# Relational graph convolution, gating, int8 linear layer, GCN and routed experts

A Trainium2 kernel in Tile, and a series of changes to it. Each change is traced through the code, then its result is given.

The kernel normalizes 625 rows in five tiles `X[t]` and counts edges per relation, source and destination by accumulating indirect DMAs into the DRAM tile `table`. For each column half `h` it forms the `root` and `rel_w` products on the tensor engine and adds the normalized aggregations into `X[t]`; a tanh gate, an int8 linear layer and a graph convolution over the summed counts follow. The last part routes every token to two of eight experts: zeros and then indirect scatters fill `xs`, each expert stores its rows in `eo`, and indirect gathers fetch them back to be added into `X[t]`. Pools of rotating slots hold weights, work tiles and PSUM results. The framework derives the waits from the tracked accesses of each tile; `after` adds dependencies by hand, and `declare_no_dep` removes those between scatters that touch different rows.

## The inputs

The reference program's inputs, by name, type and shape:

~~~text
x: float32 [625, 1024]
src: int32 [20625]
dst: int32 [20625]
edge_type_8: int32 [20625]
L0_gnn_weight: float32 [8, 1024, 1024]
L0_gnn_root: float32 [1024, 1024]
L0_gnn_bias: float32 [1024]
L0_gnn_w_gate: float32 [2048, 1024]
L0_gnn_b_gate: float32 [1024]
L0_ffn_weight_int8: int8 [1024, 1024]
L0_ffn_weight_scale: float32 [1024, 1]
L0_ffn_bias: float32 [1024]
L1_gnn_W: float32 [1024, 1024]
L1_gnn_b: float32 [1024]
L1_ffn_router_w: float32 [1024, 8]
L1_ffn_w1: float32 [8, 1024, 256]
L1_ffn_b1: float32 [8, 256]
L1_ffn_w2: float32 [8, 256, 1024]
L1_ffn_b2: float32 [8, 1024]
L1_ffn_sw1: float32 [1024, 256]
L1_ffn_sb1: float32 [256]
L1_ffn_sw2: float32 [256, 1024]
L1_ffn_sb2: float32 [1024]
~~~

## The kernel

This version passes the check below.

~~~python
from contextlib import ExitStack
import concourse.bass as bass
import concourse.tile as tile
from concourse import mybir
from concourse.masks import make_identity
from concourse._compat import with_exitstack
F32 = mybir.dt.float32
BF16 = mybir.dt.bfloat16
I32 = mybir.dt.int32
I8 = mybir.dt.int8
AF = mybir.ActivationFunctionType
ALU = mybir.AluOpType
AX = mybir.AxisListType
PSUM = bass.MemoryType.PSUM
DRAM = bass.MemoryType.DRAM
N = 625
D = 1024
P = 125
NT = N // P
KD = D // 128
HC = 512
R = 8
E = 20625
ET = E // P
EG = 3
EB = 33
BEFORE = 1024.0
NE = 8
F = 256
CAP = 196
CP = CAP // 2
EPS = 1e-5
MAGIC = 12582912.0
NN = N * N
ZC = 509
COLS = 48 * ZC
@with_exitstack
def gnn_ffn_kernel(
    ctx: ExitStack,
    tc: tile.TileContext,
    x: bass.AP,
    src: bass.AP,
    dst: bass.AP,
    etype: bass.AP,
    rel_w: bass.AP,
    root: bass.AP,
    rel_b: bass.AP,
    w_gate: bass.AP,
    b_gate: bass.AP,
    q_wT: bass.AP,
    q_scale: bass.AP,
    q_bias: bass.AP,
    gcn_wT: bass.AP,
    gcn_b: bass.AP,
    router_w: bass.AP,
    w1: bass.AP,
    b1: bass.AP,
    w2: bass.AP,
    b2: bass.AP,
    sw1: bass.AP,
    sb1: bass.AP,
    sw2: bass.AP,
    sb2: bass.AP,
    out: bass.AP,
):
    nc = tc.nc
    const = ctx.enter_context(tc.tile_pool(name="const", bufs=1))
    keep = ctx.enter_context(tc.tile_pool(name="keep", bufs=1))
    small = ctx.enter_context(tc.tile_pool(name="small", bufs=4))
    rows = ctx.enter_context(tc.tile_pool(name="rows", bufs=1))
    dram = ctx.enter_context(tc.tile_pool(name="dram", bufs=1, space=DRAM))
    ps_mm = ctx.enter_context(tc.tile_pool(name="ps_mm", bufs=4, space=PSUM))
    ps_tr = ctx.enter_context(tc.tile_pool(name="ps_tr", bufs=2, space=PSUM))
    ps_sm = ctx.enter_context(tc.tile_pool(name="ps_sm", bufs=2, space=PSUM))
    wts = ctx.enter_context(tc.tile_pool(name="wts", bufs=4))
    def after(d, earlier):
        for e in earlier:
            tc.add_manual_dep(
                d.ins,
                e.ins.name,
                mybir.DependencyInfo(mybir.DependencyClass.Sync, mybir.DependencyReason.DATA),
                reason="memory that indices choose",
            )
    def mm_tile():
        return ps_mm.tile([128, HC], F32, tag="mm", name="mm")
    def row_tile(pool, v, n, tag):
        t = pool.tile([n, v.shape[0]], F32, tag=tag, name=tag)
        nc.sync.dma_start(t, bass.AP(tensor=v.tensor, offset=v.offset, ap=[[0, n], [1, v.shape[0]]]))
        return t
    def w_chunk(pool, w, k0, c0, nk=4, cols=HC):
        t = pool.tile([128, nk, cols], F32, tag="w", name="w")
        nc.sync.dma_start(
            t, w[k0 * 128 : (k0 + nk) * 128, c0 : c0 + cols].rearrange("(k p) n -> p k n", p=128)
        )
        return t
    def rsqrt(y, v, shape):
        s = small.tile(shape, F32, tag="rq_s", name="rq_s")
        nc.scalar.activation(s, v, AF.Sqrt)
        y0 = small.tile(shape, F32, tag="rq_y", name="rq_y")
        nc.vector.reciprocal(y0, s)
        t = small.tile(shape, F32, tag="rq_t", name="rq_t")
        nc.vector.tensor_mul(t, v, y0)
        nc.vector.tensor_mul(t, t, y0)
        nc.vector.tensor_scalar(t, t, -0.5, 1.5, op0=ALU.mult, op1=ALU.add)
        nc.vector.tensor_mul(y, y0, t)
    def ln_stats(mean_rstd, v):
        st = small.tile([P, 2, 6], F32, tag="ln_st", name="ln_st")
        for c in range(2):
            nc.vector.bn_stats(st[:, c, :], v[:, c * HC : (c + 1) * HC])
        mv = small.tile([P, 2], F32, tag="ln_mv", name="ln_mv")
        nc.vector.bn_aggr(mv, st.rearrange("p a b -> p (a b)"))
        nc.vector.tensor_copy(mean_rstd[:, 0:1], mv[:, 0:1])
        ve = small.tile([P, 1], F32, tag="ln_ve", name="ln_ve")
        nc.vector.tensor_scalar_add(ve, mv[:, 1:2], EPS)
        rsqrt(mean_rstd[:, 1:2], ve, [P, 1])
    def ln_apply(o, v, mean_rstd):
        nc.vector.tensor_scalar(
            o, v, mean_rstd[:, 0:1], mean_rstd[:, 1:2], op0=ALU.subtract, op1=ALU.mult
        )
    def layernorm(o, v):
        mr = small.tile([P, 2], F32, tag="ln_mr", name="ln_mr")
        ln_stats(mr, v)
        ln_apply(o, v, mr)
    def transposed(oT, c0, v, n, evacuate=None):
        for g in range(KD // 4):
            ps = ps_tr.tile([128, 4, 128], F32, tag="tr", name="tr")
            for k in range(4):
                f = (4 * g + k) * 128
                nc.tensor.transpose(ps[:, k, :n], v[:, f : f + 128], ident[:n, :n])
            o = oT[:, 4 * g : 4 * g + 4, c0 : c0 + n]
            if evacuate is None:
                nc.scalar.copy(o, ps[:, :, :n])
            else:
                evacuate(o, ps[:, :, :n])
    ident = const.tile([128, 128], F32, name="ident")
    make_identity(nc, ident)
    ones = const.tile([P, P], F32, name="ones")
    nc.vector.memset(ones, 1.0)
    tri = const.tile([P, P], F32, name="tri")
    nc.gpsimd.affine_select(
        tri, ones, pattern=[[1, P]], compare_op=ALU.is_gt, fill=0.0, base=0, channel_multiplier=-1
    )
    xT = keep.tile([128, KD, N], F32, name="xT")
    X = [keep.tile([P, D], F32, name=f"X{t}") for t in range(NT)]
    mr0 = [keep.tile([P, 2], F32, name=f"mr{t}") for t in range(NT)]
    rc = keep.tile([P, R, NT], F32, name="rc")
    btot = keep.tile([P, NT, N], F32, name="btot")
    table = dram.tile([128 * COLS, 1], F32, name="table")
    xs = dram.tile([NE * CAP + 2 * N, D], F32, name="xs")
    eo = dram.tile([NE * CAP, D], F32, name="eo")
    edges = ctx.enter_context(ExitStack())
    ep = edges.enter_context(tc.tile_pool(name="ep", bufs=1))
    ew = edges.enter_context(tc.tile_pool(name="ew", bufs=2))
    raw = ep.tile([P, 3, ET], I32, name="raw")
    for i, v in enumerate((src, dst, etype)):
        nc.scalar.dma_start(raw[:, i, :], v.rearrange("(p t) -> p t", p=P))
    for t in range(NT):
        nc.sync.dma_start(X[t], x[t * P : (t + 1) * P, :])
        ln_stats(mr0[t], X[t])
        ln_apply(X[t], X[t], mr0[t])
        transposed(xT, t * P, X[t], P)
    zero = ep.tile([128, ZC], F32, name="zero")
    nc.gpsimd.memset(zero, 0.0)
    table_rows = table.rearrange("(p c z) o -> p c (z o)", p=128, z=ZC)
    group = [
        nc.scalar.dma_start(
            table_rows[:, c : c + 12, :], zero[:, None, :].to_broadcast([128, 12, ZC])
        )
        for c in range(0, 48, 12)
    ]
    fl = ep.tile([P, 3, ET], F32, name="fl")
    nc.vector.tensor_copy(fl, raw)
    key = ep.tile([P, ET], F32, name="key")
    nc.vector.scalar_tensor_tensor(
        key, fl[:, 0, :], float(N), fl[:, 1, :], op0=ALU.mult, op1=ALU.add
    )
    nc.vector.scalar_tensor_tensor(
        key, fl[:, 2, :], float(NN), key, op0=ALU.mult, op1=ALU.add
    )
    spare = ep.tile([P, EB // EG, EG], F32, name="spare")
    nc.gpsimd.iota(
        spare,
        pattern=[[0, EB // EG], [P, EG]],
        base=0,
        channel_multiplier=1,
        allow_small_or_imprecise_dtypes=True,
    )
    nc.vector.tensor_scalar_add(spare, spare, float(R * NN))
    spare = spare.rearrange("p a b -> p (a b)")
    one_row = ep.tile([P, EG * P], F32, name="one_row")
    nc.gpsimd.memset(one_row, 1.0)
    wm = ep.tile([P, EG, EG * P], F32, name="wm")
    for j in range(EG):
        nc.gpsimd.affine_select(
            wm[:, j, :],
            one_row,
            pattern=[[1, EG * P]],
            compare_op=ALU.is_ge,
            fill=BEFORE,
            base=-P * j,
            channel_multiplier=-1,
        )
    hits = ep.tile([P, ET], F32, name="hits")
    idx = ep.tile([P, ET], I32, name="idx")
    for b in range(ET // EB):
        for g in range(b * EB // EG, (b + 1) * EB // EG):
            ps = ps_tr.tile([128, 4, 128], F32, tag="tr", name="tr")
            kr = ps.rearrange("p a b -> p (a b)")[:P, : EG * P]
            for j in range(EG):
                c = g * EG + j
                nc.tensor.transpose(
                    kr[:, j * P : (j + 1) * P], key[:, c : c + 1].to_broadcast([P, P]), ident[:P, :P]
                )
            for j in range(EG):
                c = g * EG + j
                junk = ew.tile([P, EG * P], F32, tag="junk", name="junk")
                nc.vector.scalar_tensor_tensor(
                    junk,
                    kr,
                    key[:, c : c + 1],
                    wm[:, j, :],
                    op0=ALU.is_equal,
                    op1=ALU.mult,
                    accum_out=hits[:, c : c + 1],
                )
        s = slice(b * EB, (b + 1) * EB)
        first = ew.tile([P, EB], F32, tag="first", name="first")
        nc.vector.tensor_scalar(first, hits[:, s], BEFORE - 0.5, None, op0=ALU.is_lt)
        dd = ew.tile([P, EB], F32, tag="dd", name="dd")
        nc.vector.tensor_sub(dd, key[:, s], spare)
        nc.vector.tensor_mul(dd, dd, first)
        nc.vector.tensor_add(idx[:, s], dd, spare)
        for g in range(b * EB // EG, (b + 1) * EB // EG):
            sent = []
            for j in range(EG):
                c = g * EG + j
                d = nc.gpsimd.indirect_dma_start(
                    out=table,
                    out_offset=bass.IndirectOffsetOnAxis(ap=idx[:, c : c + 1], axis=0),
                    in_=hits[:, c : c + 1],
                    in_offset=None,
                    compute_op=ALU.add,
                )
                for other in sent:
                    tc.declare_no_dep(d.ins, other.ins, reason="keys of a group differ")
                after(d, group)
                sent.append(d)
            group = sent
    rel_b_row = row_tile(rows, rel_b, P, "row")
    with tc.tile_pool(name="yp", bufs=1) as yp, tc.tile_pool(name="bp", bufs=7) as bp:
        counts = table[: R * NN, :].rearrange("(r s d) o -> r s (d o)", r=R, s=N)
        def product(w, h, done):
            ch = [w_chunk(wts, w, 4 * i, h * HC) for i in range(2)]
            for t in range(NT):
                ps = mm_tile()
                for k in range(KD):
                    nc.tensor.matmul(
                        ps[:P, :],
                        xT[:, k, t * P : (t + 1) * P],
                        ch[k // 4][:, k % 4, :],
                        start=(k == 0),
                        stop=(k == KD - 1),
                    )
                done(t, ps[:P, :])
        for h in range(2):
            hs = slice(h * HC, (h + 1) * HC)
            y = yp.tile([P, R, NT, HC], F32, tag="y", name="y")
            def root_done(t, ps):
                nc.vector.tensor_add(X[t][:, hs], ps, rel_b_row[:, hs])
            product(root, h, root_done)
            for r in range(R):
                product(rel_w[r], h, lambda t, ps: nc.scalar.copy(y[:, r, t, :], ps))
            for r in range(R):
                bt = []
                for k in range(NT):
                    b = bp.tile([P, N], F32, tag="b", name="b")
                    after(nc.sync.dma_start(b, counts[r, k * P : (k + 1) * P, :]), group)
                    bt.append(b)
                    if h == 0:
                        if r == 0:
                            nc.gpsimd.tensor_copy(btot[:, k, :], b)
                        else:
                            nc.gpsimd.tensor_add(btot[:, k, :], btot[:, k, :], b)
                for t in range(NT):
                    ps = mm_tile()
                    if h == 0:
                        cn = ps_sm.tile([128, 128], F32, tag="sm", name="cn")
                    for k in range(NT):
                        a = bt[k][:, t * P : (t + 1) * P]
                        nc.tensor.matmul(
                            ps[:P, :], a, y[:, r, k, :], start=(k == 0), stop=(k == NT - 1)
                        )
                        if h == 0:
                            nc.tensor.matmul(
                                cn[:P, :1], a, ones[:, :1], start=(k == 0), stop=(k == NT - 1)
                            )
                    if h == 0:
                        c1 = small.tile([P, 1], F32, tag="c1", name="c1")
                        nc.vector.tensor_scalar_max(c1, cn[:P, :1], 1.0)
                        nc.vector.reciprocal(rc[:, r, t : t + 1], c1)
                    nc.vector.scalar_tensor_tensor(
                        X[t][:, hs],
                        ps[:P, :],
                        rc[:, r, t : t + 1],
                        X[t][:, hs],
                        op0=ALU.mult,
                        op1=ALU.add,
                    )
    edges.close()
    late = ctx.enter_context(tc.tile_pool(name="late", bufs=4))
    work = ctx.enter_context(tc.tile_pool(name="work", bufs=2))
    with tc.tile_pool(name="gp", bufs=1) as gp:
        b_gate_row = row_tile(work, b_gate, P, "row")
        uT = gp.tile([128, KD, N], F32, name="uT")
        th, sm = [], []
        for t in range(NT):
            transposed(uT, t * P, X[t], P)
            sm.append(gp.tile([P, D], F32, name=f"sm{t}"))
            nc.sync.dma_start(sm[t], x[t * P : (t + 1) * P, :])
            xn = work.tile([P, D], F32, tag="xn", name="xn")
            ln_apply(xn, sm[t], mr0[t])
            th.append(gp.tile([P, D], F32, name=f"th{t}"))
            nc.scalar.activation(th[t], X[t], AF.Tanh)
            nc.vector.tensor_sub(th[t], th[t], xn)
            nc.gpsimd.tensor_add(sm[t], sm[t], xn)
        for h in range(2):
            hs = slice(h * HC, (h + 1) * HC)
            ch = [w_chunk(wts if h == 0 else late, w_gate, 4 * i, h * HC) for i in (2, 3, 0, 1)]
            for t in range(NT):
                ts = slice(t * P, (t + 1) * P)
                ps = mm_tile()
                for k in range(2 * KD):
                    lhs = xT if k < KD else uT
                    nc.tensor.matmul(
                        ps[:P, :],
                        lhs[:, k % KD, ts],
                        ch[k // 4][:, k % 4, :],
                        start=(k == 0),
                        stop=(k == 2 * KD - 1),
                    )
                z = work.tile([P, HC], F32, tag="z", name="z")
                nc.vector.tensor_add(z, ps[:P, :], b_gate_row[:, hs])
                nc.vector.tensor_mul(z, z, th[t][:, hs])
                nc.vector.tensor_add(X[t][:, hs], z, sm[t][:, hs])
    with tc.tile_pool(name="qp", bufs=1) as qp:
        q_scale_row = row_tile(work, q_scale, P, "row")
        q_bias_row = row_tile(work, q_bias, P, "row")
        w32 = qp.tile([128, KD, D // 4], I32, name="w32")
        nc.sync.dma_start(w32, q_wT.rearrange("(k p) n -> p k n", p=128))
        w8 = w32.rearrange("p k n -> p (k n)").bitcast(I8).rearrange("p (k n) -> p k n", k=KD)
        wb = qp.tile([128, KD, D], BF16, name="wb")
        for k in range(KD):
            nc.gpsimd.tensor_copy(wb[:, k, :], w8[:, k, :])
        am = qp.tile([P, NT], F32, name="am")
        xq = []
        for t in range(NT):
            xq.append(qp.tile([P, D], F32, name=f"xq{t}"))
            layernorm(xq[t], X[t])
            nc.vector.tensor_reduce(
                am[:, t : t + 1], xq[t], AX.X, ALU.max, apply_absolute_value=True
            )
            nc.gpsimd.tensor_add(X[t], X[t], q_bias_row)
        am1 = small.tile([P, 1], F32, tag="am1", name="am1")
        nc.vector.tensor_reduce(am1, am, AX.X, ALU.max)
        ps = ps_sm.tile([128, 128], F32, tag="sm", name="amT")
        nc.tensor.transpose(ps[:P, :P], am1.to_broadcast([P, P]), ident[:P, :P])
        xs_scale = small.tile([P, 1], F32, tag="xs_scale", name="xs_scale")
        nc.vector.tensor_reduce(xs_scale, ps[:P, :P], AX.X, ALU.max)
        nc.vector.tensor_scalar(
            xs_scale, xs_scale, 1.0 / 127.0, EPS, op0=ALU.mult, op1=ALU.max
        )
        inv = small.tile([P, 1], F32, tag="inv", name="inv")
        nc.vector.reciprocal(inv, xs_scale)
        qT = qp.tile([128, KD, N], BF16, name="qT")
        def unround(o, ps):
            nc.vector.tensor_scalar_add(o, ps, -MAGIC)
        for t in range(NT):
            nc.vector.tensor_scalar(xq[t], xq[t], inv, 127.0, op0=ALU.mult, op1=ALU.min)
            nc.vector.tensor_scalar(xq[t], xq[t], -128.0, MAGIC, op0=ALU.max, op1=ALU.add)
            transposed(qT, t * P, xq[t], P, unround)
        for t in range(NT):
            for h in range(2):
                hs = slice(h * HC, (h + 1) * HC)
                ps = mm_tile()
                for k in range(KD):
                    nc.tensor.matmul(
                        ps[:P, :],
                        qT[:, k, t * P : (t + 1) * P],
                        wb[:, k, hs],
                        start=(k == 0),
                        stop=(k == KD - 1),
                    )
                z = work.tile([P, HC], F32, tag="z", name="z")
                nc.vector.scalar_tensor_tensor(
                    z, ps[:P, :], xs_scale, q_scale_row[:, hs], op0=ALU.mult, op1=ALU.mult
                )
                nc.vector.tensor_add(X[t][:, hs], X[t][:, hs], z)
    with tc.tile_pool(name="cp", bufs=1) as cp:
        gcn_b_row = row_tile(work, gcn_b, P, "row")
        deg = cp.tile([P, NT], F32, name="deg")
        nc.vector.tensor_reduce(deg, btot, AX.X, ALU.add)
        nc.vector.tensor_scalar_add(deg, deg, 1.0)
        dis = cp.tile([P, NT], F32, name="dis")
        rsqrt(dis, deg, [P, NT])
        aT = cp.tile([P, NT, N], F32, name="aT")
        for k in range(NT):
            nc.vector.tensor_add(
                btot[:, k, k * P : (k + 1) * P], btot[:, k, k * P : (k + 1) * P], ident[:P, :P]
            )
            for j0, j1 in ((0, 4), (4, NT)):
                ps = ps_tr.tile([128, 4, 128], F32, tag="tr", name="tr")
                for j in range(j0, j1):
                    nc.tensor.transpose(
                        ps[:P, j - j0, :P], btot[:, k, j * P : (j + 1) * P], ident[:P, :P]
                    )
                nc.scalar.copy(aT[:, j0:j1, k * P : (k + 1) * P], ps[:P, : j1 - j0, :P])
        for t in range(NT):
            xn = work.tile([P, D], F32, tag="xn", name="xn")
            layernorm(xn, X[t])
            transposed(xT, t * P, xn, P)
        y = cp.tile([P, NT, D], F32, name="hcol")
        for h in range(2):
            hs = slice(h * HC, (h + 1) * HC)
            ch = [w_chunk(wts, gcn_wT, 4 * i, h * HC) for i in range(2)]
            for t in range(NT):
                ps = mm_tile()
                for k in range(KD):
                    nc.tensor.matmul(
                        ps[:P, :],
                        xT[:, k, t * P : (t + 1) * P],
                        ch[k // 4][:, k % 4, :],
                        start=(k == 0),
                        stop=(k == KD - 1),
                    )
                z = work.tile([P, HC], F32, tag="z", name="z")
                nc.vector.tensor_add(z, ps[:P, :], gcn_b_row[:, hs])
                nc.scalar.mul(y[:, t, hs], z, dis[:, t : t + 1])
        for t in range(NT):
            for h in range(2):
                hs = slice(h * HC, (h + 1) * HC)
                ps = mm_tile()
                for k in range(NT):
                    nc.tensor.matmul(
                        ps[:P, :],
                        aT[:, k, t * P : (t + 1) * P],
                        y[:, k, hs],
                        start=(k == 0),
                        stop=(k == NT - 1),
                    )
                nc.vector.scalar_tensor_tensor(
                    X[t][:, hs],
                    ps[:P, :],
                    dis[:, t : t + 1],
                    X[t][:, hs],
                    op0=ALU.mult,
                    op1=ALU.add,
                )
    mp = ctx.enter_context(tc.tile_pool(name="mp", bufs=1))
    scoped = ctx.enter_context(ExitStack())
    sp = scoped.enter_context(tc.tile_pool(name="sp", bufs=1))
    zrow = sp.tile([CP, D], F32, name="zrow")
    nc.gpsimd.memset(zrow, 0.0)
    xs_rows = xs[: NE * CAP, :].rearrange("(c p) f -> p c f", p=CP)
    cleared = [
        nc.scalar.dma_start(
            xs_rows[:, c : c + 4, :], zrow[:, None, :].to_broadcast([CP, 4, D])
        )
        for c in range(0, 2 * NE, 4)
    ]
    rw = mp.tile([128, KD, NE], F32, name="rw")
    nc.scalar.dma_start(rw, router_w.rearrange("(k p) e -> p k e", p=128))
    b1_sb = mp.tile([128, NE, 2], F32, name="b1_sb")
    nc.scalar.dma_start(b1_sb, b1)
    sb1_sb = mp.tile([128, 2], F32, name="sb1_sb")
    nc.scalar.dma_start(sb1_sb, sb1)
    sb2_row = row_tile(work, sb2, P, "row")
    io8 = mp.tile([P, NT, NE], F32, name="io8")
    nc.gpsimd.iota(
        io8,
        pattern=[[0, NT], [1, NE]],
        base=-NE,
        channel_multiplier=0,
        allow_small_or_imprecise_dtypes=True,
    )
    unkept = mp.tile([P, 2, NT], F32, name="unkept")
    nc.gpsimd.iota(
        unkept,
        pattern=[[N, 2], [P, NT]],
        base=NE * CAP,
        channel_multiplier=1,
        allow_small_or_imprecise_dtypes=True,
    )
    xn5 = []
    ps_lg = ps_sm.tile([128, 128], F32, tag="sm", name="lg")
    for t in range(NT):
        xn5.append(sp.tile([P, D], F32, name=f"xn5_{t}"))
        layernorm(xn5[t], X[t])
        transposed(xT, t * P, xn5[t], P)
        for k in range(KD):
            nc.tensor.matmul(
                ps_lg[:P, t * NE : (t + 1) * NE],
                xT[:, k, t * P : (t + 1) * P],
                rw[:, k, :],
                start=(k == 0),
                stop=(k == KD - 1),
            )
    S3 = [P, NT, NE]
    def tile3(name):
        return mp.tile(S3, F32, name=name)
    def tile2(name):
        return mp.tile([P, NT], F32, name=name)
    def wide(v):
        return v[:, :, None].to_broadcast(S3)
    gates = tile3("gates")
    nc.vector.tensor_copy(gates.rearrange("p t e -> p (t e)"), ps_lg[:P, : NT * NE])
    red = tile2("red")
    nc.vector.tensor_reduce(red, gates, AX.X, ALU.max)
    nc.vector.tensor_sub(gates, gates, wide(red))
    nc.scalar.activation(gates, gates, AF.Exp)
    nc.vector.tensor_reduce(red, gates, AX.X, ALU.add)
    nc.vector.reciprocal(red, red)
    nc.vector.tensor_mul(gates, gates, wide(red))
    masks = mp.tile([P, NT, 2, NE], F32, name="masks")
    best = [tile2("best0"), tile2("best1")]
    def argmax_mask(i, v):
        top = tile2(f"top{i}")
        nc.vector.tensor_reduce(top, v, AX.X, ALU.max)
        eq = tile3(f"eq{i}")
        nc.vector.tensor_tensor(eq, v, wide(top), ALU.is_equal)
        nc.vector.tensor_mul(eq, eq, io8)
        nc.vector.tensor_reduce(best[i], eq, AX.X, ALU.min)
        nc.vector.tensor_tensor(masks[:, :, i, :], io8, wide(best[i]), ALU.is_equal)
    argmax_mask(0, gates)
    rest = tile3("rest")
    nc.vector.tensor_scalar(rest, masks[:, :, 0, :], -1.0, 1.0, op0=ALU.mult, op1=ALU.add)
    nc.vector.tensor_mul(rest, rest, gates)
    argmax_mask(1, rest)
    ps = ps_sm.tile([128, 128], F32, tag="sm", name="pos")
    pos_ps = ps[:P, : (NT + 1) * 2 * NE].rearrange("p (t c) -> p t c", t=NT + 1)
    mflat = masks.rearrange("p t i e -> p t (i e)")
    for t in range(NT + 1):
        for j in range(t):
            nc.tensor.matmul(
                pos_ps[:, t, :], ones, mflat[:, j, :], start=(j == 0), stop=(t == NT and j == t - 1)
            )
        if t < NT:
            nc.tensor.matmul(pos_ps[:, t, :], tri, mflat[:, t, :], start=(t == 0), stop=True)
    pos = mp.tile([P, NT + 1, 2, NE], F32, name="posn")
    nc.vector.tensor_copy(pos.rearrange("p t i e -> p t (i e)"), pos_ps)
    taken = mp.tile([P, 1, NE], F32, name="taken")
    nc.vector.tensor_scalar_min(taken, pos[:, NT:, 0, :], float(CAP))
    nc.vector.tensor_add(pos[:, :NT, 1, :], pos[:, :NT, 1, :], taken.to_broadcast(S3))
    gv = []
    slot = mp.tile([P, 2, NT], F32, name="slot")
    dest = mp.tile([P, 2, NT], F32, name="dest")
    for i in range(2):
        mc = tile3(f"mc{i}")
        nc.vector.tensor_scalar(mc, pos[:, :NT, i, :], float(CAP), None, op0=ALU.is_lt)
        nc.vector.tensor_mul(mc, mc, masks[:, :, i, :])
        tmp = tile3(f"tmp{i}")
        g = tile2(f"g{i}")
        nc.vector.tensor_mul(tmp, gates, mc)
        nc.vector.tensor_reduce(g, tmp, AX.X, ALU.add)
        gv.append(g)
        loc = tile2(f"loc{i}")
        tmp2 = tile3(f"tmpl{i}")
        nc.vector.tensor_mul(tmp2, pos[:, :NT, i, :], mc)
        nc.vector.tensor_reduce(loc, tmp2, AX.X, ALU.add)
        kept = tile2(f"kept{i}")
        nc.vector.tensor_reduce(kept, mc, AX.X, ALU.add)
        at = tile2(f"at{i}")
        nc.vector.tensor_scalar(at, best[i], float(NE), float(CAP), op0=ALU.add, op1=ALU.mult)
        nc.vector.tensor_add(slot[:, i, :], at, loc)
        nc.vector.tensor_sub(at, slot[:, i, :], unkept[:, i, :])
        nc.vector.tensor_mul(at, at, kept)
        nc.vector.tensor_add(dest[:, i, :], at, unkept[:, i, :])
    slot_i = mp.tile([P, 2, NT], I32, name="slot_i")
    nc.vector.tensor_copy(slot_i, slot)
    dest_i = mp.tile([P, 2, NT], I32, name="dest_i")
    nc.vector.tensor_copy(dest_i, dest)
    den = tile2("den")
    nc.vector.tensor_add(den, gv[0], gv[1])
    nc.vector.tensor_scalar_max(den, den, 1.1920928955078125e-07)
    nc.vector.reciprocal(den, den)
    for i in range(2):
        nc.vector.tensor_mul(gv[i], gv[i], den)
    sent = []
    for i in range(2):
        for t in range(NT):
            d = nc.gpsimd.indirect_dma_start(
                out=xs,
                out_offset=bass.IndirectOffsetOnAxis(ap=dest_i[:, i, t : t + 1], axis=0),
                in_=xn5[t],
                in_offset=None,
            )
            for other in sent:
                tc.declare_no_dep(d.ins, other.ins, reason="every token has rows of its own")
            after(d, cleared)
            sent.append(d)
    hT = sp.tile([128, 2, N], F32, name="hT")
    w = w_chunk(late, sw1, 0, 0, nk=KD, cols=F)
    for f in range(2):
        for c0, c1 in ((0, 3 * P), (3 * P, N)):
            ps = mm_tile()
            for k in range(KD):
                nc.tensor.matmul(
                    ps[:, : c1 - c0],
                    w[:, k, f * 128 : (f + 1) * 128],
                    xT[:, k, c0:c1],
                    start=(k == 0),
                    stop=(k == KD - 1),
                )
            nc.scalar.activation(
                hT[:, f, c0:c1], ps[:, : c1 - c0], AF.Silu, bias=sb1_sb[:, f : f + 1]
            )
    w = w_chunk(late, sw2, 0, 0, nk=2, cols=D)
    for t in range(NT):
        for h in range(2):
            hs = slice(h * HC, (h + 1) * HC)
            ps = mm_tile()
            for f in range(2):
                nc.tensor.matmul(
                    ps[:P, :],
                    hT[:, f, t * P : (t + 1) * P],
                    w[:, f, hs],
                    start=(f == 0),
                    stop=(f == 1),
                )
            z = work.tile([P, HC], F32, tag="z", name="z")
            nc.vector.tensor_add(z, ps[:P, :], sb2_row[:, hs])
            nc.vector.scalar_tensor_tensor(
                X[t][:, hs], z, 0.1, X[t][:, hs], op0=ALU.mult, op1=ALU.add
            )
    scoped.close()
    with tc.tile_pool(name="xp", bufs=2) as xp:
        for e in range(NE):
            xe = xp.tile([CP, 2, D], F32, tag="xe", name="xe")
            after(nc.sync.dma_start(xe, xs_rows[:, 2 * e : 2 * e + 2, :]), sent)
            b2_row = xp.tile([CP, D], F32, tag="b2", name="b2")
            nc.sync.dma_start(
                b2_row, bass.AP(tensor=b2.tensor, offset=b2.offset + e * D, ap=[[0, CP], [1, D]])
            )
            wa = w_chunk(wts, w1[e], 0, 0, nk=KD, cols=F)
            wz = w_chunk(late, w2[e], 0, 0, nk=2, cols=D)
            xeT = xp.tile([128, KD, CAP], F32, tag="xeT", name="xeT")
            for j in range(2):
                transposed(xeT, j * CP, xe[:, j, :], CP)
            he = xp.tile([128, 2, CAP], F32, tag="he", name="he")
            for f in range(2):
                ps = mm_tile()
                for k in range(KD):
                    nc.tensor.matmul(
                        ps[:, :CAP],
                        wa[:, k, f * 128 : (f + 1) * 128],
                        xeT[:, k, :],
                        start=(k == 0),
                        stop=(k == KD - 1),
                    )
                nc.scalar.activation(
                    he[:, f, :], ps[:, :CAP], AF.Silu, bias=b1_sb[:, e, f : f + 1]
                )
            ye = xp.tile([CP, 2, D], F32, tag="ye", name="ye")
            for j in range(2):
                for h in range(2):
                    hs = slice(h * HC, (h + 1) * HC)
                    ps = mm_tile()
                    for f in range(2):
                        nc.tensor.matmul(
                            ps[:CP, :],
                            he[:, f, j * CP : (j + 1) * CP],
                            wz[:, f, hs],
                            start=(f == 0),
                            stop=(f == 1),
                        )
                    nc.vector.tensor_add(ye[:, j, hs], ps[:CP, :], b2_row[:, hs])
            nc.sync.dma_start(
                eo[e * CAP : (e + 1) * CAP, :].rearrange("(j p) f -> p j f", p=CP), ye
            )
        for t in range(NT):
            for i in range(2):
                r = work.tile([P, D], F32, tag="xn", name="r")
                nc.gpsimd.indirect_dma_start(
                    out=r,
                    out_offset=None,
                    in_=eo,
                    in_offset=bass.IndirectOffsetOnAxis(ap=slot_i[:, i, t : t + 1], axis=0),
                )
                nc.vector.scalar_tensor_tensor(
                    X[t], r, gv[i][:, t : t + 1], X[t], op0=ALU.mult, op1=ALU.add
                )
            nc.sync.dma_start(out[t * P : (t + 1) * P, :], X[t])
_INS = [
    "x", "src", "dst", "edge_type_8", "L0_gnn_weight", "L0_gnn_root", "L0_gnn_bias",
    "L0_gnn_w_gate", "L0_gnn_b_gate", "L0_ffn_weight_int8", "L0_ffn_weight_scale", "L0_ffn_bias",
    "L1_gnn_W", "L1_gnn_b", "L1_ffn_router_w", "L1_ffn_w1", "L1_ffn_b1", "L1_ffn_w2", "L1_ffn_b2",
    "L1_ffn_sw1", "L1_ffn_sb1", "L1_ffn_sw2", "L1_ffn_sb2",
]
_LAYOUT = {
    "L0_ffn_weight_int8": lambda a: a.T.copy().view("int32"),
    "L0_ffn_weight_scale": lambda a: a.reshape(-1),
    "L1_gnn_W": lambda a: a.T,
    "L1_ffn_b1": lambda a: a.reshape(NE, 2, 128).transpose(2, 0, 1),
    "L1_ffn_sb1": lambda a: a.reshape(2, 128).T,
}
_OUTS = [((N, D), "float32")]
def kernel(**inputs):
    import numpy as _np
    import concourse.bacc as _bacc
    import concourse.tile as _tile
    from concourse import mybir as _mybir
    from concourse.bass_utils import run_bass_kernel_spmd as _run
    nc = _bacc.Bacc("TRN2", target_bir_lowering=False, num_devices=1)
    arrays, args = {}, []
    for name in _INS:
        a = _np.asarray(inputs[name])
        a = _np.ascontiguousarray(_LAYOUT.get(name, lambda v: v)(a))
        arrays[f"in_{name}_dram"] = a
        args.append(nc.dram_tensor(f"in_{name}_dram", a.shape, _mybir.dt.from_np(a.dtype), kind="ExternalInput").ap())
    for i, (shape, dtype) in enumerate(_OUTS):
        dt = _mybir.dt.from_np(_np.dtype(dtype))
        args.append(nc.dram_tensor(f"out_{i}_dram", shape, dt, kind="ExternalOutput").ap())
    with _tile.TileContext(nc) as tc:
        gnn_ffn_kernel(tc, *args)
    r = _run(nc, [arrays], core_ids=[0])
    got = tuple(r.results[0][f"out_{i}_dram"] for i in range(len(_OUTS)))
    return got[0]
~~~

## The check

Each version is built for the chip and then run in the instruction-level simulator with its race detector on. The run must end, and the outputs must be finite and agree with the reference within bounds. A version can fail by a data race (a PSUM bank conflict among them), a semaphore race, a deadlock, NaN or inf, wrong values, a read of memory that it has not written, or a refusal by the build. The simulator fills memory that was never written with NaN and refuses most reads of bytes that still belong to an earlier tile. Tile gives a tile its slot at its first write; tiles of one tag take their slots in the order in which the code first writes them, while other ready work may be reordered; a deadlock over slots is found when the kernel is built.

## Change 1, to the kernel above

~~~diff
--- before.py
+++ after.py
@@ -262,14 +262,19 @@
                         stop=(k == KD - 1),
                     )
                 done(t, ps[:P, :])
+        def product_root(h):
+            hs = slice(h * HC, (h + 1) * HC)
+            product(
+                root, h, lambda t, ps: nc.vector.tensor_add(X[t][:, hs], ps, rel_b_row[:, hs])
+            )
         for h in range(2):
             hs = slice(h * HC, (h + 1) * HC)
             y = yp.tile([P, R, NT, HC], F32, tag="y", name="y")
-            def root_done(t, ps):
-                nc.vector.tensor_add(X[t][:, hs], ps, rel_b_row[:, hs])
-            product(root, h, root_done)
             for r in range(R):
                 product(rel_w[r], h, lambda t, ps: nc.scalar.copy(y[:, r, t, :], ps))
+            if h == 0:
+                product_root(0)
+                product_root(1)
             for r in range(R):
                 bt = []
                 for k in range(NT):
@@ -676,9 +681,10 @@
             nc.sync.dma_start(
                 eo[e * CAP : (e + 1) * CAP, :].rearrange("(j p) f -> p j f", p=CP), ye
             )
+    with tc.tile_pool(name="fin", bufs=8) as fin:
         for t in range(NT):
             for i in range(2):
-                r = work.tile([P, D], F32, tag="xn", name="r")
+                r = fin.tile([P, D], F32, tag="r", name="r")
                 nc.gpsimd.indirect_dma_start(
                     out=r,
                     out_offset=None,
~~~

The change computes both halves of the `root` product at `h == 0`, after the `rel_w` products, and takes the final `r` tiles from a new eight-slot `fin` pool opened after `xp` closes. Two things are to be checked: whether each half of `X[t]` holds its root result before any aggregation adds to it, and whether `fin` takes only space that `xp` tiles have released.

`product` calls `done` at once for each of five `t`. So `product_root(0)` writes columns 0:512 of every `X[t]` and `product_root(1)` columns 512:1024, each with its own `hs`. The earlier readers of `X[t]`, `ln_stats`, `ln_apply` and the transposes into `xT`, precede both calls and are tracked as write-after-read; the `rel_w` products do not write `X[t]`. Aggregation at `h == 0` touches columns 0:512 alone and follows both calls. At `h == 1` it finds columns 512:1024 as `product_root(1)` left them. Each half holds its root result first.

`fin` takes 8 × 4096 B = 32 KiB per partition. `xp` held 2 × (8192 + 4096 + 6272 + 1568 + 8192) B, or 55.3 KiB, and closes before `fin` opens, so the room exists. The first write of a slot is the gather into `r`; it waits for the release of the `xp` tiles in those bytes, and a release follows every accessor, the store of `ye` included. The ninth and tenth `r` wait for the vector reads of the first two.

Verdict: it passes the check.

Result: the version passed the check.

## Change 2, to the kernel above

This one passes the check and is taken as given; a later change starts from it.

~~~diff
--- before.py
+++ after.py
@@ -345,9 +345,8 @@
     with tc.tile_pool(name="qp", bufs=1) as qp:
         q_scale_row = row_tile(work, q_scale, P, "row")
         q_bias_row = row_tile(work, q_bias, P, "row")
-        w32 = qp.tile([128, KD, D // 4], I32, name="w32")
-        nc.sync.dma_start(w32, q_wT.rearrange("(k p) n -> p k n", p=128))
-        w8 = w32.rearrange("p k n -> p (k n)").bitcast(I8).rearrange("p (k n) -> p k n", k=KD)
+        w8 = qp.tile([128, KD, D], I8, name="w8")
+        nc.sync.dma_start(w8, q_wT.rearrange("(k p) n -> p k n", p=128))
         wb = qp.tile([128, KD, D], BF16, name="wb")
         for k in range(KD):
             nc.gpsimd.tensor_copy(wb[:, k, :], w8[:, k, :])
@@ -595,7 +594,6 @@
             )
             for other in sent:
                 tc.declare_no_dep(d.ins, other.ins, reason="every token has rows of its own")
-            after(d, cleared)
             sent.append(d)
     hT = sp.tile([128, 2, N], F32, name="hT")
     w = w_chunk(late, sw1, 0, 0, nk=KD, cols=F)
@@ -635,7 +633,7 @@
     with tc.tile_pool(name="xp", bufs=2) as xp:
         for e in range(NE):
             xe = xp.tile([CP, 2, D], F32, tag="xe", name="xe")
-            after(nc.sync.dma_start(xe, xs_rows[:, 2 * e : 2 * e + 2, :]), sent)
+            nc.sync.dma_start(xe, xs_rows[:, 2 * e : 2 * e + 2, :])
             b2_row = xp.tile([CP, D], F32, tag="b2", name="b2")
             nc.sync.dma_start(
                 b2_row, bass.AP(tensor=b2.tensor, offset=b2.offset + e * D, ap=[[0, CP], [1, D]])
@@ -696,7 +694,7 @@
     "L1_ffn_sw1", "L1_ffn_sb1", "L1_ffn_sw2", "L1_ffn_sb2",
 ]
 _LAYOUT = {
-    "L0_ffn_weight_int8": lambda a: a.T.copy().view("int32"),
+    "L0_ffn_weight_int8": lambda a: a.T,
     "L0_ffn_weight_scale": lambda a: a.reshape(-1),
     "L1_gnn_W": lambda a: a.T,
     "L1_ffn_b1": lambda a: a.reshape(NE, 2, 128).transpose(2, 0, 1),
~~~

## Change 3, on top of change 2

~~~diff
--- before.py
+++ after.py
@@ -594,6 +594,7 @@
             )
             for other in sent:
                 tc.declare_no_dep(d.ins, other.ins, reason="every token has rows of its own")
+            after(d, cleared)
             sent.append(d)
     hT = sp.tile([128, 2, N], F32, name="hT")
     w = w_chunk(late, sw1, 0, 0, nk=KD, cols=F)
@@ -633,7 +634,7 @@
     with tc.tile_pool(name="xp", bufs=2) as xp:
         for e in range(NE):
             xe = xp.tile([CP, 2, D], F32, tag="xe", name="xe")
-            nc.sync.dma_start(xe, xs_rows[:, 2 * e : 2 * e + 2, :])
+            after(nc.sync.dma_start(xe, xs_rows[:, 2 * e : 2 * e + 2, :]), sent)
             b2_row = xp.tile([CP, D], F32, tag="b2", name="b2")
             nc.sync.dma_start(
                 b2_row, bass.AP(tensor=b2.tensor, offset=b2.offset + e * D, ap=[[0, CP], [1, D]])
~~~

The change puts back `after(d, cleared)` on each scatter into `xs` and `after(..., sent)` on each `xe` load, leaving the int8 load of `w8` in place. Two things are to be checked: whether every scatter is ordered after the zeroing writes and before every `xe` load, and whether the DMA into `w8` and its `gpsimd` copy into `wb` preserve the int8 weights.

`cleared` holds four DMAs of 4 × 98 = 392 rows, together rows 0 to 1567 of `xs`. Each of the ten scatters passes through `after(d, cleared)`, which adds a dependency of class `Sync` on all four. Each of the eight `xe` loads gets the same on the ten members of `sent`. The pairs that `declare_no_dep` exempts share no row: kept tokens have distinct slots, and `unkept` gives every other token a row `1568 + 625 * i + 125 * t + p` of its own, at most 2817. So zeros, scatters and loads follow one another.

The host passes `a.T` as contiguous int8, 1024 bytes a row. `"(k p) n -> p k n"` places row `k * 128 + p` in `w8[p, k, :]`, 8 KiB per partition, with int8 at both ends of the DMA. `nc.gpsimd.tensor_copy(wb[:, k, :], w8[:, k, :])` reads the tile after the load has landed, by the tracked read-after-write. Integers from -128 to 127 are exact in bfloat16, so the weights are preserved.

Verdict: it passes the check.

Result: the version passed the check.

## Change 4, on top of change 1

~~~diff
--- before.py
+++ after.py
@@ -270,11 +270,11 @@
         for h in range(2):
             hs = slice(h * HC, (h + 1) * HC)
             y = yp.tile([P, R, NT, HC], F32, tag="y", name="y")
+            def root_done(t, ps):
+                nc.vector.tensor_add(X[t][:, hs], ps, rel_b_row[:, hs])
+            product(root, h, root_done)
             for r in range(R):
                 product(rel_w[r], h, lambda t, ps: nc.scalar.copy(y[:, r, t, :], ps))
-            if h == 0:
-                product_root(0)
-                product_root(1)
             for r in range(R):
                 bt = []
                 for k in range(NT):
~~~

The change moves the `root` product back to the start of each `h` pass through `root_done`, leaving `product_root` uncalled and the `fin` pool in place. Two things are to be checked: whether `root_done` writes each `hs` half of `X[t]` before that half's aggregation reads it, and whether the eight `r` slots of `fin` fit and reuse only bytes that `xp` has released.

In each `h` pass `product(root, h, root_done)` runs five times through `nc.vector.tensor_add(X[t][:, hs], ps, rel_b_row[:, hs])`, and `hs` is the slice of the current pass because `product` calls `done` immediately. The aggregation's `scalar_tensor_tensor` on the same `X[t][:, hs]` stands later in that pass, so it is a tracked reader of the result. The pass `h == 0` writes columns 0:512 of `X[t]` only, and `h == 1` overwrites 512:1024, whose last earlier users are `ln_apply` and the transposes into `xT`; that write-after-read is tracked too. `product_root` emits nothing, since no line calls it.

The eight slots of `fin` are 4096 B each, 32 KiB per partition. `xp` occupied 2 × 28320 B = 55.3 KiB and is closed by then, so they fit. A slot is taken at the gather into `r`, which waits until the `xp` tiles lying there are released, after their last reads by matmuls, vector adds and the `ye` stores. With ten gathers, the ninth and tenth also wait for the `scalar_tensor_tensor` reads of the first two.

Verdict: it passes the check.

Result: the version passed the check.

## Change 5, on top of change 1

~~~diff
--- before.py
+++ after.py
@@ -681,10 +681,9 @@
             nc.sync.dma_start(
                 eo[e * CAP : (e + 1) * CAP, :].rearrange("(j p) f -> p j f", p=CP), ye
             )
-    with tc.tile_pool(name="fin", bufs=8) as fin:
         for t in range(NT):
             for i in range(2):
-                r = fin.tile([P, D], F32, tag="r", name="r")
+                r = work.tile([P, D], F32, tag="xn", name="r")
                 nc.gpsimd.indirect_dma_start(
                     out=r,
                     out_offset=None,
~~~

The change returns the final gather to the `xn` slots of `work`, inside the `xp` scope, and keeps both `product_root` calls at `h == 0`. Two things are to be checked: whether each gather into `r` waits for the last reader of its `xn` slot, and whether `product_root(1)` writes the second half of `X[t]` after its earlier readers and before that half's aggregation.

`work` has `bufs=2`, and its tag `xn` has served ten tiles before the gather: five in the gate loop and five before the graph convolution. The last two are read by the tensor-engine transposes into `xT`; their slots are released after those reads, so the first two `r` wait for them. The third `r` needs the slot of the first, which is free when its `scalar_tensor_tensor` into `X[t]` is done. That instruction needs only its own, earlier gather, `gv[i]` and `X[t]`, so no circle of waits arises. All of these tiles are `[P, D]` in F32, 4096 B per partition.

`product_root(1)` writes columns 512:1024 of `X[t]` while `h == 0`. The previous readers are `ln_stats`, `ln_apply` and the transposes into `xT`, earlier in the code and tracked as write-after-read. The aggregation of `h == 0` adds to columns 0:512 and never touches the second half. Aggregation of that half starts at `h == 1` and reads `X[t][:, hs]` as a tracked successor of `product_root(1)`, with no write between the two.

Verdict: it passes the check.

Result: the version passed the check.

## Change 6, to the kernel above

~~~diff
--- before.py
+++ after.py
@@ -631,11 +631,10 @@
             nc.vector.scalar_tensor_tensor(
                 X[t][:, hs], z, 0.1, X[t][:, hs], op0=ALU.mult, op1=ALU.add
             )
-    scoped.close()
     with tc.tile_pool(name="xp", bufs=2) as xp:
         for e in range(NE):
             xe = xp.tile([CP, 2, D], F32, tag="xe", name="xe")
-            after(nc.sync.dma_start(xe, xs_rows[:, 2 * e : 2 * e + 2, :]), sent)
+            nc.sync.dma_start(xe, xs_rows[:, 2 * e : 2 * e + 2, :])
             b2_row = xp.tile([CP, D], F32, tag="b2", name="b2")
             nc.sync.dma_start(
                 b2_row, bass.AP(tensor=b2.tensor, offset=b2.offset + e * D, ap=[[0, CP], [1, D]])
~~~

The change removes `scoped.close()`, so `sp` stays open during the expert loop, and drops the manual dependency of the `xe` loads on `sent`. Two things are to be checked: whether `xp` fits in SBUF beside `sp` and the other open pools, and whether each `xe` load is ordered after every scatter in `sent` that can write its rows of `xs`.

`xp` has two slots for each of five tags: `xe` 8192 B, `b2` 4096 B, `xeT` 8 × 196 × 4 = 6272 B, `he` 1568 B and `ye` 8192 B. That makes 2 × 28320 B, or 55.3 KiB per partition. Without `scoped.close()`, `sp` keeps `zrow`, five `xn5` tiles and `hT`, 28.9 KiB. Beside it stay `keep` with 52.1 KiB (`xT`, `X`, `btot`), `wts` and `late` with 32 KiB each, `work` with 20 KiB, and `const`, `small`, `rows` and `mp` with 10.5 KiB together.

The sum is 175.5 KiB. The Trainium skill's page on SBUF gives about 208 KiB usable per partition, so less than 33 KiB is free when `with tc.tile_pool(name="xp", bufs=2) as xp:` asks for 55.3 KiB. The pool cannot be placed.

The `xe` loads now rest on the tracked accesses of `xs` alone, but that question is not reached: the build stops at `xp`, and nothing is simulated.

Verdict: the build refuses it.

Result: the version was refused by the build.

~~~text
ValueError: Not enough space for pool "xp" with 55.3125 kb per partition, max_allocated=0 in MemoryType.SB. There was 32.34375 kb per partition left
  Pool allocated at kernel.py:634
  line 722, in kernel: gnn_ffn_kernel(tc, *args)
~~~

## Change 7, to the kernel above

~~~diff
--- before.py
+++ after.py
@@ -595,7 +595,6 @@
             )
             for other in sent:
                 tc.declare_no_dep(d.ins, other.ins, reason="every token has rows of its own")
-            after(d, cleared)
             sent.append(d)
     hT = sp.tile([128, 2, N], F32, name="hT")
     w = w_chunk(late, sw1, 0, 0, nk=KD, cols=F)
~~~

The change removes `after(d, cleared)` from the scatters into `xs` and keeps the dependency of the `xe` loads on `sent`. Two things are to be checked: whether every scatter in `sent` is ordered after all the zeroing DMAs in `cleared` that cover its rows, and whether each `xe` load finds the rows of `xs` that no token fills already zeroed.

`cleared` is four DMAs on the scalar queue, at `c` = 0, 4, 8 and 12, each writing 4 × 98 rows through `xs_rows`, a view of rows 0 to 1567 of `xs`. A scatter declares `out=xs`, the whole tile of 2818 rows, so its write overlaps all four and the access history yields write-after-write dependencies. `declare_no_dep` takes pairs of scatters only and leaves the zeroing DMAs alone. The Trainium skill's page on DMA says that a semaphore wait happens on the issuing sequencer before dispatch. Scatters behind a waiting one on the gpsimd queue therefore also start after the zeros have landed.

Rows that no token fills are written by `cleared` alone, because dropped tokens go to the rows from 1568 up that `unkept` names. Each `xe` load carries `after(..., sent)` and so follows all ten scatters, which themselves follow the zeros; its own read of `xs_rows` overlaps the zeroing writes as well. Every one of the 196 rows per expert is thus written, as a token or as zeros, when it is loaded.

Verdict: it passes the check.

Result: the version passed the check.

## Change 8, on top of change 4

~~~diff
--- before.py
+++ after.py
@@ -681,10 +681,9 @@
             nc.sync.dma_start(
                 eo[e * CAP : (e + 1) * CAP, :].rearrange("(j p) f -> p j f", p=CP), ye
             )
-    with tc.tile_pool(name="fin", bufs=8) as fin:
         for t in range(NT):
             for i in range(2):
-                r = fin.tile([P, D], F32, tag="r", name="r")
+                r = work.tile([P, D], F32, tag="xn", name="r")
                 nc.gpsimd.indirect_dma_start(
                     out=r,
                     out_offset=None,
~~~

The change returns the final gather from `fin` to the two `xn` slots of `work` inside the `xp` scope, with `root_done` still run at the start of each `h` pass. Two things are to be checked: whether each `r` gets an `xn` slot whose earlier readers are done, and whether each gather through `slot_i` follows every write of `eo` it may read.

The tag `xn` of `work` has two slots of 4096 B. The two tiles that hold them before the gather come from the loop in front of the graph convolution, where `transposed(xT, t * P, xn, P)` reads each one on the tensor engine. A release follows every accessor, so the first two `r` are written after those transposes. From the third on, `r` waits for the vector `scalar_tensor_tensor` that read the `r` two before it, and that instruction depends on nothing later than its own gather. The ten gathers pass through the two slots without a circle.

The eight stores into `eo` write `eo[e * CAP : (e + 1) * CAP, :]`, 196 disjoint rows each, 1568 in all, which is the whole tile. A gather names `in_=eo` without a slice, so it is a reader of all eight stores and waits for each to complete. Its indices stay inside: `slot` is `(best + 8) * 196 + loc`, with `loc` at most 195 and 0 for a dropped token, hence at most 1567. No row is read unwritten.

Verdict: it passes the check.

Result: the version passed the check.
